# A change to a kernel

A Trainium2 kernel in raw Bass. Each change is traced through the code before it is run; then its result is given, and at the end why.

## The inputs

From the reference program:

~~~python
kernel_name = 'mk_macaron_d1_jaxref_r8_e040f0'
~~~

The reference program's inputs, by name, type and shape:

~~~text
L0_attn_batch: float32 [32, 256, 128]
L0_attn_W_qkv: float32 [128, 384]
L0_attn_u_qkv: float32 [384]
L0_attn_sigma_qkv: float32 [1]
L0_attn_W_proj: float32 [128, 128]
L0_attn_u_proj: float32 [128]
L0_attn_sigma_proj: float32 [1]
L0_ffn_waff: float32 [8, 128]
L0_ffn_W1: float32 [8, 128, 512]
L0_ffn_b1: float32 [8, 512]
L0_ffn_W2: float32 [8, 512, 128]
L0_ffn_b2: float32 [8, 128]
L0_ffn_affinity_threshold: float32 []
~~~

## The kernel

This version passes the check below. Parts that the changes do not touch are left out, as marked.

~~~python
import numpy as np
import concourse.bass as bass
from concourse import mybir
from contextlib import ExitStack
F32 = mybir.dt.float32
BF16 = mybir.dt.bfloat16
I32 = mybir.dt.int32
ALU = mybir.AluOpType
ACT = mybir.ActivationFunctionType
AX = mybir.AxisListType
P = 128
D = 128
E, F = 8, 512
FC = F // P
B, S = 32, 256
TPB = S // P
T = B * S
NT = T // P
G = E + 1
NS = NT + G - 1
U = 8
BANK = 512
NSX = NS + U
XW = D + 4
H, HD = 16, 8
# ... lines 26 to 28 left out
def ds(start, n):
    return bass.ds(start, n)
class Mem:
# ... lines 32 to 34 left out
    def clear(self):
        if self.sems:
            for n in range(min(self.sems), max(self.sems) + 1):
                if n in self.sems and n - 1 not in self.sems:
                    end = n
                    while end in self.sems:
                        end += 1
                    self.nc.gpsimd.sem_clear(range(n, end))
            self.nc.all_engine_barrier()
    def sb(self, name, shape, dt=F32):
        return self.ctx.enter_context(self.nc.sbuf_tensor(name, shape, dt))
    def ps(self, name, shape, dt=F32):
        size = int(np.prod(shape[1:]))
        whole = self.ctx.enter_context(self.nc.psum_tensor(name, [P, -(-size // BANK) * BANK], dt))
        out = whole[:, 0:size]
        return out if len(shape) == 2 else out.rearrange("p (a b) -> p a b", a=shape[1])
    def sem(self, name):
        sem = self.ctx.enter_context(self.nc.semaphore(name))
        self.sems.append(sem.num)
        return sem
class Steps:
    def __init__(self, engine, sem):
        self.engine, self.sem, self.n = engine, sem, 0
    def step(self, ins):
        self.n += 1
        ins.then_inc(self.sem, 1)
        self.engine.wait_ge(self.sem, self.n)
def preamble(nc, m, io, c):
    ctx = ExitStack()
    with ctx:
# ... lines 65 to 73 stand in the diff
        const_rows = t.sb("const_rows", [G, D])
        rest_rows = t.sb("rest_rows", [G, D])
        const_parts = t.sb("const_parts", [G, 3, D], BF16)
        w_raw, u_row = t.sb("w_raw", [P, 4 * D]), t.sb("u_row", [P, 4 * D])
        sig = t.sb("sig", [P, 2])
        prod = t.sb("prod", [P, 4 * D])
        u2 = t.sb("u2", [P, 4 * D])
        v_bc = [t.sb(f"v_bc{w}", [P, P]) for w in range(2)]
        col = t.sb("col", [P, 16])
        sq = t.sb("sq", [P, E])
        half = t.sb("half", [P, E])
        mhalf = t.sb("mhalf", [P, 2])
        iota_i = t.sb("iota_i", [P, P], I32)
        part_i = t.sb("part_i", [P, 1], I32)
        tile_i = t.sb("tile_i", [P, NT], I32)
        down_i = t.sb("down_i", [P, E], I32)
        pm = [t.ps(f"pre{i}", [P, 512]) for i in range(8)]
        w_in, w_ffn, parts_out = t.sem("w_in"), t.sem("w_ffn"), t.sem("parts_out")
# ... lines 92 to 109 stand in the diff
                (u_row[:, parts[0]], io["uqkv"].partition_broadcast(P)),
                (u_row[:, parts[1]], io["uproj"].partition_broadcast(P)),
                (sig[:, 0:1], io["sqkv"].partition_broadcast(P)),
                (sig[:, 1:2], io["sproj"].partition_broadcast(P)),
                (c.thr[:, :], io["thr"].partition_broadcast(P)),
            ]:
                sp.dma_start(dst, src).then_inc(w_in, 16)
# ... lines 117 to 131 stand in the diff
            g = nc.gpsimd
            for n, eye in enumerate((c.ident, c.identb)):
                g.memset(eye[:, :], 0.0).then_inc(made, 1)
                pool.wait_ge(made, n + 1)
                g.affine_select(out=eye[:, :], in_=eye[:, :], compare_op=ALU.not_equal, fill=1.0,
                                base=0, pattern=[[-1, P]], channel_multiplier=1).then_inc(early, 1)
            g.memset(c.ones[:, :], 1.0).then_inc(early, 1)
            g.memset(half[:, :], 0.5).then_inc(early, 1)
            g.memset(mhalf[:, :], -0.5).then_inc(early, 1)
            g.iota(iota_i[:, :], pattern=[[1, P]], base=0, channel_multiplier=0).then_inc(ints, 1)
            g.iota(part_i[:, :], pattern=[[0, 1]], base=0, channel_multiplier=1).then_inc(ints, 1)
            g.iota(tile_i[:, :], pattern=[[1, NT]], base=1, channel_multiplier=0).then_inc(ints, 1)
            g.iota(down_i[:, :], pattern=[[-1, E]], base=E, channel_multiplier=0).then_inc(ints, 1)
            g.memset(c.onesb[:, :], 1.0).then_inc(made, 1)
            g.memset(c.tri[:, :], 1.0).then_inc(made, 1)
            g.memset(c.tie[:, :, :], 0.0).then_inc(made, 1)
# ... lines 148 to 160 stand in the diff
                            base=0, pattern=[[-P, TPB], [1, S]], channel_multiplier=-1).then_inc(made, 1)
            g.affine_select(out=c.mask[:, :, :], in_=c.mask[:, :, :], compare_op=ALU.is_ge, fill=-3e38,
                            base=0, pattern=[[0, 4], [-1, P]], channel_multiplier=1).then_inc(made, 1)
            pool.wait_ge(early, 5)
            pool.wait_ge(powask, 1)
            g.tensor_tensor(c.wnorm[:, :], sq[:, :], half[:, :], ALU.pow).then_inc(pows, 1)
            for n in range(2):
                pool.wait_ge(powask, n + 2)
                g.tensor_tensor(col[:, 8 + 2 * n:10 + 2 * n], col[:, 4:6], mhalf[:, :], ALU.pow).then_inc(pows, 1)
        @blk.scalar
        def _(act):
            act.wait_ge(b1_t, 1)
# ... lines 173 to 178 stand in the diff
            pe.wait_ge(early, 5)
            nc.tensor.transpose(pm[0][:, 0:E * FC], b1_chunks[:, :], c.ident[0:E * FC, 0:E * FC]).then_inc(b1_t, 1)
            nc.tensor.transpose(pm[1][:, 0:E], waff_n[:, :], c.ident[0:E, 0:E]).then_inc(small_t, 1)
            pe.wait_ge(ask, 1)
            nc.tensor.matmul(pm[1][:, 16:16 + E], c.ones[:, :], sq[:, :], start=True, stop=True).then_inc(told, 1)
            pe.wait_ge(ask, 2)
            nc.tensor.matmul(pm[4][:, 0:2], c.ones[:, :], col[:, 2:4], start=True, stop=True).then_inc(told, 1)
            pe.wait_ge(ask, 3)
            for w in range(2):
                last = nc.tensor.matmul(pm[5][:, parts[w]], v_bc[w][:, :], w_raw[:, parts[w]], start=True, stop=True)
            last.then_inc(told, 1)
            pe.wait_ge(ask, 4)
            nc.tensor.matmul(pm[4][:, 0:2], c.ones[:, :], col[:, 2:4], start=True, stop=True).then_inc(told, 1)
            pe.wait_ge(b1_g, 1)
            pe.wait_ge(w_ffn, 32)
            for n in range(E * FC):
                last = nc.tensor.matmul(pm[2][0:E, 0:D], gelu_b1[:, n * E:(n + 1) * E], c.w2[:, n // FC, n % FC, :],
                                        start=(n == 0), stop=(n == E * FC - 1))
            last.then_inc(k_done, 1)
            pe.wait_ge(ask, 5)
            nc.tensor.matmul(pm[3][0:G, 0:D], c.ones[0:E, 0:G], b2_rows[:, :], start=True, stop=True).then_inc(told, 1)
        @blk.vector
        def _(dve):
# ... lines 202 to 220 stand in the diff
            dve.wait_ge(told, 1)
            v.tensor_copy(sq[:, :], pm[1][:, 16:16 + E]).then_inc(powask, 1)
            dve.wait_ge(pows, 1)
            dve.wait_ge(early, 5)
            s.step(v.tensor_tensor(prod[:, :], w_raw[:, :], u_row[:, :], ALU.mult))
            for w in range(2):
                s.step(v.tensor_reduce(col[:, w:w + 1], prod[:, parts[w]], axis=AX.X, op=ALU.add))
            v.tensor_tensor(col[:, 2:4], col[:, 0:2], col[:, 0:2], ALU.mult).then_inc(ask, 1)
            dve.wait_ge(told, 2)
            v.tensor_copy(col[:, 4:6], pm[4][:, 0:2]).then_inc(powask, 1)
            dve.wait_ge(pows, 2)
            s.step(v.tensor_tensor(col[:, 0:2], col[:, 0:2], col[:, 8:10], ALU.mult))
            s.step(v.tensor_scalar(v_bc[0][:, :], c.ones[:, :], col[:, 0:1], None, ALU.mult))
            v.tensor_scalar(v_bc[1][:, :], c.ones[:, :], col[:, 1:2], None, ALU.mult).then_inc(ask, 1)
            dve.wait_ge(told, 3)
            s.step(v.tensor_copy(u2[:, :], pm[5][:, :]))
            s.step(v.tensor_tensor(prod[:, :], u2[:, :], u2[:, :], ALU.mult))
            s.step(v.tensor_reduce(col[:, 4:5], prod[:, parts[0]], axis=AX.X, op=ALU.add))
            v.tensor_reduce(col[:, 5:6], prod[:, parts[1]], axis=AX.X, op=ALU.add).then_inc(powask, 1)
# ... lines 240 to 243 left out
            v.tensor_tensor(col[:, 2:4], col[:, 6:8], col[:, 0:2], ALU.mult).then_inc(ask, 1)
# ... lines 245 to 258 left out
            v.tensor_tensor(b2_rows[:, :], b2_rows[:, :], own_rows[0:E, :], ALU.add).then_inc(ask, 1)
            dve.wait_ge(told, 5)
            s.step(v.tensor_tensor(const_rows[:, :], pm[3][0:G, 0:D], own_rows[:, :], ALU.subtract))
            for r in range(3):
                rows = const_rows if r == 0 else rest_rows
                s.step(v.tensor_copy(const_parts[:, r, :], rows[:, :]))
                v.tensor_tensor(rest_rows[:, :], rows[:, :], const_parts[:, r, :], ALU.subtract).then_inc(const_split, 1)
                dve.wait_ge(const_split, r + 1)
def token_stats(nc, m, io, c, x_dram):
    ctx = ExitStack()
    with ctx:
        t = Mem(nc, ctx)
        TS = 4
        NB = NT // TS
        NX = 4
        x_row = [t.sb(f"ts_x{k}", [P, TS, XW]) for k in range(NX)]
# ... lines 275 to 277 left out
        xn = [t.sb(f"ts_xn{k}", [P, TS, D]) for k in range(2)]
        xn_t = [t.sb(f"ts_xnt{k}", [P, TS * P]) for k in range(2)]
        p_t = [t.ps(f"ts_pt{k}", [P, TS * P]) for k in range(2)]
        p_n = [t.ps(f"ts_pn{k}", [P, TS, E]) for k in range(2)]
        x_in = [t.sem(f"ts_in{k}") for k in range(NX)]
        x_out = [t.sem(f"ts_out{k}") for k in range(NX)]
        pad, bn_done, mv_done, var_done, rstd, xnorm_done, xn_done, tr, tr_out, num, num_out = (
            t.sem(f"ts_{n}") for n in "pad bn mv var rstd xnorm xn tr tro num numo".split())
        passed = t.sem("ts_passed")
        blk = ctx.enter_context(nc.Block())
        x_v = x_dram.rearrange("(b k p) d -> p b k d", k=TS, p=P)
        row_v = io["rows"].rearrange("(b k p) w -> p b k w", k=TS, p=P)
        def wait(eng, s, n):
            if not isinstance(n, int) or n > 0:
                eng.wait_ge(s, n)
# ... lines 293 to 301 left out
        def _(sp):
            def load(b, k, first, last):
                if not isinstance(b, int) or b >= NX:
                    sp.wait_ge(x_out[k], (b - k) * (16 // NX))
                    sp.sem_inc(passed, 1)
                    sp.wait_ge(xn_done, (b - (NX - 1)) * TS)
                    sp.sem_inc(passed, 1)
                    sp.wait_ge(xnorm_done, b - (NX - 1))
                    sp.sem_inc(passed, 1)
                sp.dma_start(x_row[k][:, :, 0:D], x_v[:, ds(b, 1), :, :]).then_inc(x_in[k], 16)
            run(sp, load)
        @blk.gpsimd
        def _(pool):
            g = nc.gpsimd
            g.memset(powers[:, :, 0:1], -0.5).then_inc(pad, 1)
            g.memset(powers[:, :, 1:2], 0.5).then_inc(pad, 1)
            for k in range(NX):
                g.memset(x_row[k][:, :, D + 3:XW], 0.0).then_inc(pad, 1)
            pool.wait_ge(pad, NX + 2)
            def roots(b, k, first, last):
                pool.wait_ge(var_done, b + 1)
                g.tensor_tensor(x_row[k][:, :, D + 1:D + 3], vare[:, k % 2, :, :], powers[:, :, :], ALU.pow).then_inc(rstd, 1)
                pool.wait_ge(rstd, b + 1)
                g.tensor_tensor(c.xnorm[:, ds(b * TS, TS)], x_row[k][:, :, D + 1], x_row[k][:, :, D + 2], ALU.mult).then_inc(xnorm_done, 1)
            run(pool, roots)
        @blk.scalar
        def _(act):
            act.wait_ge(pad, NX + 2)
            def numbers(b, k):
                act.wait_ge(num, b + 1)
                nc.scalar.activation(c.num[:, ds(b * TS, TS), :], p_n[k % 2][:, :, :], ACT.Copy).then_inc(num_out, 1)
            def step(b, k, first, last):
                act.wait_ge(rstd, b + 1)
                act.dma_start(row_v[:, ds(b, 1), :, :], x_row[k][:, :, :]).then_inc(x_out[k], 16)
                act.wait_ge(tr, b * TS + TS)
                nc.scalar.activation(xn_t[k % 2][:, :], p_t[k % 2][:, :], ACT.Copy).then_inc(tr_out, 1)
                if not first:
                    numbers(b - 1, (k - 1) % NX)
                if last:
                    numbers(b, k)
            run(act, step)
            for k in range(NX):
                act.wait_ge(x_out[k], 16 * (NB // NX))
        @blk.vector
        def _(dve):
            v = nc.vector
            def stats(b, k):
                q = k % 2
                dve.wait_ge(x_in[k], b * (16 // NX) + (16 - k * (16 // NX)))
                for j in range(TS):
                    v.bn_stats(bn[:, q, j, :], x_row[k][:, j, 0:D]).then_inc(bn_done, 1)
                dve.wait_ge(bn_done, b * TS + TS)
                dve.sem_inc(passed, 1)
                for j in range(TS):
                    v.bn_aggr(x_row[k][:, j, D:D + 2], bn[:, q, j, :]).then_inc(mv_done, 1)
                dve.wait_ge(mv_done, b * TS + TS)
                v.tensor_copy(vare[:, q, :, 1], x_row[k][:, :, D + 1])
                v.tensor_scalar(vare[:, q, :, 0], x_row[k][:, :, D + 1], LN_EPS, None, ALU.add).then_inc(var_done, 1)
            def norm(b, k):
                dve.wait_ge(rstd, b + 1)
                wait(dve, tr, (b - 1) * TS)
                for j in range(TS):
                    v.tensor_scalar(xn[k % 2][:, j, :], x_row[k][:, j, 0:D], x_row[k][:, j, D:D + 1],
                                    x_row[k][:, j, D + 1:D + 2], ALU.subtract, ALU.mult).then_inc(xn_done, 1)
            def step(b, k, first, last):
                if first:
                    stats(b, k)
                if not last:
                    stats(b + 1, (k + 1) % NX)
                norm(b, k)
            run(dve, step)
        @blk.tensor
        def _(pe):
            def project(b, k):
                q = k % 2
                pe.wait_ge(tr_out, b + 1)
                wait(pe, num_out, b - 1)
                for j in range(TS):
                    last = nc.tensor.matmul(p_n[q][:, j, :], xn_t[q][:, j * P:(j + 1) * P], c.waff_t[:, :],
                                            start=True, stop=True)
                last.then_inc(num, 1)
            def step(b, k, first, last):
                q = k % 2
                for j in range(TS):
                    pe.wait_ge(xn_done, b * TS + (j + 1))
                    nc.tensor.transpose(p_t[q][:, j * P:(j + 1) * P], xn[q][:, j, :], c.ident[:, :]).then_inc(tr, 1)
                if not first:
                    project(b - 1, (k - 1) % NX)
                if last:
                    project(b, k)
            run(pe, step)
def consts(nc, m):
    class C:
        pass
    c = C()
    c.ident, c.ones = m.sb("ident", [P, P]), m.sb("ones", [P, P])
    c.identb, c.onesb, c.tri = (m.sb(n, [P, P], BF16) for n in ("identb", "onesb", "tri"))
    c.tie = m.sb("tie", [P, TPB, S])
# ... lines 400 to 406 stand in the diff
    c.num, c.xnorm = m.sb("num", [P, NT, E]), m.sb("xnorm", [P, NT])
    c.gidx, c.sidx = m.sb("gidx", [P, NSX], I32), m.sb("sidx", [P, NSX], I32)
    c.eid = m.sb("eid", [1, NSX], I32)
    return c
def route(nc, m, c, tag):
    ctx = ExitStack()
    with ctx:
        t = Mem(nc, ctx)
        def sb(name, shape, dt=F32):
            return t.sb(f"{tag}_{name}", shape, dt)
        def sem(name):
            return t.sem(f"{tag}_{name}")
        GT = G * NT
        den = sb("den", [P, NT, E])
        AHEAD = 2 * TPB
        both = sb("both", [P, NT + AHEAD, 2 * E])
        aff, hot = both[:, 0:NT, 0:E], both[:, 0:NT, E:2 * E]
        amax, wmax, weight = sb("amax", [P, NT]), sb("wmax", [P, NT]), sb("weight", [P, NT, E])
        cell = sb("cell", [P, 8])
# ... lines 426 to 435 left out
        NR = 4
# ... lines 437 to 446 left out
        vs, made = sem("vs"), sem("made")
        sum_ask, sum_got, e_ask, e_got = sem("sum_ask"), sem("sum_got"), sem("e_ask"), sem("e_got")
        hot_done, cut, tr, tr_out, row_b, ranked = (sem(n) for n in ("hot", "cut", "tr", "tro", "rowb", "ranked"))
        taken_done, counted, copied = sem("taken_done"), sem("counted"), sem("copied")
        s_done, onehot, put, inv = (sem(n) for n in ("s_done", "onehot", "put", "inv"))
        blk = ctx.enter_context(nc.Block())
# ... lines 453 to 455 left out
        def _(pool):
            nc.gpsimd.memset(both[:, NT:NT + AHEAD, :], 0.0).then_inc(made, 1)
            for k in range(2):
                nc.gpsimd.memset(batch_t[k][:, :], 0.0).then_inc(made, 1)
            nc.gpsimd.memset(zero[:, :], 0.0).then_inc(made, 1)
            nc.gpsimd.memset(one_row[:, :], 1.0).then_inc(made, 1)
            nc.gpsimd.memset(c.gidx[:, NS:NSX], 0).then_inc(made, 1)
            nc.gpsimd.memset(c.sidx[:, NS:NSX], 0).then_inc(made, 1)
        @blk.scalar
        def _(act):
            act.wait_ge(e_ask, 1)
            nc.scalar.activation(cell[:, 2:3], cell[:, 1:2], ACT.Exp, scale=-1.0).then_inc(e_got, 1)
            act.wait_ge(hot_done, 1)
            act.wait_ge(made, 7)
            for b in range(2):
                nc.scalar.activation(batch_s[b][:, :, :], both[:, b * TPB:(b + 1) * TPB, :], ACT.Copy).then_inc(cut, 1)
            with act.Fori(0, B // 2) as i:
                for k in range(2):
                    b = i * 2 + k
                    act.wait_ge(tr, b * 4 + 4)
                    act.wait_ge(row_b, b + 1)
                    nc.scalar.activation(batch_t[k][0:E, :], ps_t[k][0:E, :], ACT.Copy).then_inc(tr_out, 1)
                    nc.scalar.activation(batch_s[k][:, :, :], both[:, ds(b * TPB + 2 * TPB, TPB), :], ACT.Copy).then_inc(cut, 1)
        @blk.tensor
        def _(pe):
# ... lines 481 to 490 left out
            with pe.Fori(0, B // 2) as i:
                for k in range(2):
# ... lines 493 to 496 left out
                    for j in range(TPB):
                        last = nc.tensor.matmul(ps_b[k][:, j, :], batch_t[k][:, S + j * P:S + (j + 1) * P],
# ... lines 499 to 517 left out
        def _(dve):
# ... lines 519 to 551 left out
            v.tensor_tensor(taken[:, 0:E, :].rearrange("p e t -> p t e"), hot, bc(kept[:, :], full, 2), ALU.mult).then_inc(taken_done, 1)
            v.tensor_scalar(taken[:, E, :], kept[:, :], -1.0, 1.0, ALU.mult, ALU.add).then_inc(taken_done, 1)
            dve.wait_ge(made, 7)
# ... lines 555 to 583 left out
            with dve.Fori(0, NT // NR // 2) as i:
                for k in range(2):
# ... lines 586 to 588 left out
                    dve.wait_ge(put, n * NR + NR)
# ... lines 590 to 592 left out
                    v.tensor_scalar(at_t[k][:, :, 1, :], at_s[k][:, :, :], c.part[:, :], None, ALU.mult)
                    v.tensor_tensor(at_t[k][:, :, 0, :], at_s[k][:, :, :], bc(c.tile1[:, ds(n * NR, NR)], grid, 2),
                                    ALU.mult).then_inc(onehot, 1)
            s.step(v.tensor_scalar(eid_f[0][:, :], c.iota[:, 0:NSX], tile_end[:, 0:1], None, ALU.is_ge))
            for g in range(1, E):
                s.step(v.scalar_tensor_tensor(eid_f[g % 2][:, :], c.iota[:, 0:NSX], tile_end[:, g:g + 1],
                                              eid_f[(g - 1) % 2][:, :], ALU.is_ge, ALU.add))
            s.step(v.tensor_copy(c.eid[:, :], eid_f[(E - 1) % 2][0:1, :]))
            dve.wait_ge(inv, 1)
            s.step(v.tensor_scalar(lo[:, :], ps_inv[:, NS:2 * NS], float(-P), None, ALU.add))
            s.step(v.scalar_tensor_tensor(src[:, :], ps_inv[:, 0:NS], float(P), lo[:, :], ALU.mult, ALU.add))
            s.step(v.tensor_scalar(gsrc[:, :], src[:, :], 0.0, None, ALU.max))
            s.step(v.tensor_copy(c.gidx[:, 0:NS], gsrc[:, :]))
            s.step(v.tensor_scalar(away[:, :], src[:, :], 0.0, float(4 * T), ALU.is_lt, ALU.mult))
            s.step(v.tensor_tensor(away[:, :], away[:, :], src[:, :], ALU.add))
            s.step(v.tensor_copy(c.sidx[:, 0:NS], away[:, :]))
def experts(nc, m, io, c, tag, y_dram):
    ctx = ExitStack()
    with ctx:
# ... lines 612 to 763 stand in the diff
        t = Mem(nc, ctx)
        sb = lambda n, s, dt=F32: t.sb(f"at_{n}", s, dt)
        sem = lambda n: t.sem(f"at_{n}")
        two = lambda n, s, dt=F32: [sb(f"{n}{k}", s, dt) for k in range(2)]
        HP = H // 2
        PER_CG = 4
        NP = 12
        NQ = 4
        RING = 12
        LAG = 4
        ROWS = 96
# ... lines 775 to 777 left out
        xa, xr, x2 = two("xa", [P, TPB, D + 2]), two("xr", [P, TPB, D]), two("x2", [P, TPB, XW])
        bn, vare = two("bn", [P, TPB, 6]), two("vare", [P, TPB])
        bn2, vare2 = two("bn2", [P, TPB, 6]), two("vare2", [P, TPB, 2])
        xn, xt = two("xn", [P, TPB, D]), two("xt", [P, S])
# ... lines 782 to 793 left out
        pm = [t.ps(f"at_pm{k}", [P, 2 * S]) for k in range(2)]
# ... lines 795 to 797 left out
        xa_in, xr_in, row_out = ([sem(f"{n}{k}") for k in range(2)] for n in ("xa_in", "xr_in", "row_out"))
        qk_in, m_in = ([sem(f"{n}{k}") for k in range(NQ)] for n in ("qk_in", "m_in"))
        part_out = [sem(f"part_out{k}") for k in range(2)]
        (zeroed, picked, selected, mv1, bnd1, var1, rstd1, xn_done, xt_tr, xt_out, qk_mm, a_done, r_done, b_done, part_done,
         v_mm, v_out, pre_done, maxed, cuts, mp_done, mt_tr, mt_out, main_done, exped, masked, pv_done, ot_out,
         otr, rd, on_done, ont_tr, ont_out, proj_mm, x2_done, bnd2, mv2, var2, rstd2, xn2_done, x2t_tr, x2t_out, num_mm,
         num_out) = (sem(n) for n in (
# ... lines 805 to 808 left out
        xnorm_done, kb_zero = sem("xnorm"), sem("kb_zero")
        passed = sem("passed")
        NZ = NQ * 3 + 2 + 3
        blk = ctx.enter_context(nc.Block())
        x_v = x_dram.rearrange("(b k p) d -> p b k d", k=TPB, p=P)
        row_v = io["rows"].rearrange("(b k p) w -> p b k w", k=TPB, p=P)
        def wait(eng, s, n, most=None):
            if isinstance(n, int):
                n = n if most is None else min(n, most)
                if n <= 0:
                    return
            eng.wait_ge(s, n)
# ... lines 821 to 837 left out
        def _(sp):
            sp.wait_ge(zeroed, NZ)
            def turn(b, k, has):
# ... lines 841 to 846 left out
                if has(3):
# ... lines 848 to 860 left out
                    for r in range(2):
                        for row, size in ((0, 24), (24, 16), (40, 8)):
                            to, q0, k0 = 48 * r + row, 48 * r, 48 * (r + 1) - size
# ... lines 864 to 872 left out
        def _(pool):
# ... lines 874 to 887 left out
            g.affine_select(out=pick[:, :, :], in_=pick[:, :, :], compare_op=ALU.not_equal, fill=-1.0,
                            base=-ROWS, pattern=[[-1, 2], [-2, 3]], channel_multiplier=1).then_inc(picked, 1)
            def turn(b, k, has):
                for u in range(NP):
                    if has(0):
# ... lines 893 to 896 left out
                        g.affine_select(out=tile, in_=tile, compare_op=ALU.is_ge, fill=0.0, base=0,
                                        pattern=[[0, n], [1, P]], channel_multiplier=-1).then_inc(masked, 1)
# ... lines 899 to 927 left out
        def _(act):
            a = nc.scalar
            act.wait_ge(zeroed, NZ)
            def turn(b, k, has):
# ... lines 932 to 982 left out
        def _(pe):
            te = nc.tensor
            pe.wait_ge(zeroed, NZ)
            def turn(b, k, has):
# ... lines 987 to 1002 left out
                def scores_by_key(u):
# ... lines 1004 to 1010 left out
                    if w < 2:
                        for i in range(2):
                            last = te.matmul(out[:, i * S:(i + 1) * S], kb[s][:, g + 2 * w + i, r, 0:P], qs[s][:, g + 2 * w + i, :],
                                             start=True, stop=True)
                    else:
                        for j in range(4):
                            last = te.matmul(out[:, j * P:(j + 1) * P], kb[s][:, g + j, r, P:S],
                                             qs[s][:, g + j, P:S], start=True, stop=True)
                    last.then_inc(main_done, 1)
                def times_v(n, s, quad):
# ... lines 1021 to 1026 left out
                    for w in range(3):
                        src = pt[3 * quad + w]
                        for i in range(2 if w < 2 else 4):
                            j = 2 * w + i if w < 2 else i
                            cols = S if w < 2 else P
                            at = 32 * (8 * half + 2 * j + r) - 16 * r
                            last = te.matmul(out[32 * j:32 * j + 32, (half + 1) * S - cols:(half + 1) * S],
# ... lines 1034 to 1036 left out
                def small(u):
# ... lines 1038 to 1052 left out
                    if u == 3 and has(-2):
                        wait(pe, x2t_out, b - 1)
                        for j in range(TPB):
                            last = te.matmul(mi[1][:, j * E:(j + 1) * E], x2t[k % 2][:, j * P:(j + 1) * P], c.waff_t[:, :],
                                             start=True, stop=True)
                        last.then_inc(num_mm, 1)
                    if u == 4 and has(3):
                        wait(pe, r_done, b + 4)
                        for j in range(TPB):
                            last = te.matmul(mi[0][:, j * D:(j + 1) * D], xt[(k + 1) % 2][:, j * P:(j + 1) * P], c.wv[:, :],
                                             start=True, stop=True)
                        last.then_inc(v_mm, 1)
                    if u == 5 and has(-1):
                        wait(pe, ot_out, b)
                        wait(pe, num_out, b - 1)
                        for j in range(TPB):
                            for half in range(2):
                                at = (2 * j + half) * P
                                last = te.transpose(mi[1][:, at:at + P], ot[(k - 1) % 2][:, half, j * P:(j + 1) * P], c.ident[:, :])
                        last.then_inc(otr, 1)
                    if u == 7 and has(-1):
                        wait(pe, on_done, b)
                        for j in range(TPB):
                            last = te.transpose(mi[1][:, j * P:(j + 1) * P], on[(k - 1) % 2][:, j, :], c.ident[:, :])
                        last.then_inc(ont_tr, 1)
                    if u == 7 and has(1):
# ... lines 1079 to 1081 left out
                        for j in range(TPB):
                            last = te.transpose(mi[0].bitcast(BF16)[0:3 * H, j * P:(j + 1) * P],
# ... lines 1084 to 1181 left out
        io["rows"] = nc.dram_tensor("rows", (T, XW), F32, kind="Internal").ap()
# ... lines 1183 to 1205 left out
def kernel(**inputs):
# ... lines 1207 to 1209 left out
    arrays, io = {}, {}
    for short, (name, shape) in _INS.items():
        a = np.ascontiguousarray(inputs[name]).reshape(shape)
        arrays[f"in_{short}_dram"] = a
        io[short] = nc.dram_tensor(f"in_{short}_dram", shape, mybir.dt.from_np(a.dtype), kind="ExternalInput").ap()
# ... lines 1215 to 1218 left out
~~~

## The check

Each version is built for the chip and then run in the instruction-level simulator with its race detector on. The run must end, and the outputs must be finite and agree with the reference within bounds. A version can fail by a data race, a semaphore race, a deadlock, NaN or inf, wrong values, a read of memory that it has not written, or a refusal by the build. The simulator fills memory that was never written with NaN and refuses most reads of bytes that still belong to an earlier tile.

## Change 1, to the kernel above

~~~diff
--- before.py
+++ after.py
@@ -65,9 +65,6 @@
         t = Mem(nc, ctx)
         waff_n = t.sb("waff_n", [E, D])
         b1_chunks = t.sb("b1_chunks", [E * FC, P])
-        b1_rows = t.sb("b1_rows", [E, F])
-        b1_rest = t.sb("b1_rest", [E, F])
-        b1_parts = t.sb("b1_parts", [E, 3, F], BF16)
         gelu_b1 = t.sb("gelu_b1", [P, E * (E * FC + 1)])
         own_rows = t.sb("own_rows", [G, D])
         b2_rows = t.sb("b2_rows", [E, D])
@@ -92,18 +89,17 @@
         made, ints = t.sem("made"), t.sem("ints")
         early, filled, small_t = t.sem("early"), t.sem("filled"), t.sem("small_t")
         b1_t, b1_g, k_done = t.sem("b1_t"), t.sem("b1_g"), t.sem("k_done")
-        b1_split, const_split = t.sem("b1_split"), t.sem("const_split")
+        b1_kept, const_split = t.sem("b1_kept"), t.sem("const_split")
         pows, powask = t.sem("pows"), t.sem("powask")
         ask, told, vstep = t.sem("ask"), t.sem("told"), t.sem("vstep")
         blk = ctx.enter_context(nc.Block())
-        N_SMALL = 11
+        N_SMALL = 10
         parts = (slice(0, 3 * D), slice(3 * D, 4 * D))
         @blk.sync
         def _(sp):
             for dst, src in [
                 (waff_n[:, :], io["waff"]),
                 (b1_chunks[:, :], io["b1"].rearrange("e (c p) -> (e c) p", p=P)),
-                (b1_rows[:, :], io["b1"]),
                 (b2_rows[:, :], io["b2"]),
                 (w_raw[:, parts[0]], io["wqkv"]),
                 (w_raw[:, parts[1]], io["wproj"]),
@@ -117,15 +113,10 @@
             sp.dma_start(c.w2[:, 0:E, :, :], io["w2"].rearrange("e (c p) d -> p e c d", p=P)).then_inc(w_ffn, 16)
             sp.dma_start(c.w1[:, 0:E, :], io["w1"].rearrange("e d f -> d e f")).then_inc(w_ffn, 16)
             sp.wait_ge(filled, 3)
-            sp.wait_ge(b1_split, 3)
-            for f in range(FC):
-                for r in range(3):
-                    sp.dma_start(c.b1s[3 * f + r:3 * f + r + 1, 0:E, :],
-                                 b1_parts[:, r, f * P:(f + 1) * P].unsqueeze(1)).then_inc(parts_out, 16)
             sp.wait_ge(const_split, 3)
             for r in range(3):
                 sp.dma_start(c.cst[r:r + 1, :, :], const_parts[:, r, :].unsqueeze(1)).then_inc(parts_out, 16)
-            sp.wait_ge(parts_out, 16 * 3 * (FC + 1))
+            sp.wait_ge(parts_out, 16 * 3)
             sp.wait_ge(w_ffn, 32)
         @blk.gpsimd
         def _(pool):
@@ -148,13 +139,7 @@
             g.memset(c.mask[:, :, :], 0.0).then_inc(made, 1)
             g.memset(c.w1[:, E, :], 0.0).then_inc(made, 1)
             g.memset(c.w2[:, E, :, :], 0.0).then_inc(made, 1)
-            g.memset(c.chunk[:, :, :], 1.0).then_inc(made, 1)
-            pool.wait_ge(made, 9)
-            g.affine_select(out=c.chunk[:, :, :], in_=c.chunk[:, :, :], compare_op=ALU.is_ge, fill=0.0,
-                            base=0, pattern=[[-3, FC], [0, P]], channel_multiplier=1).then_inc(made, 1)
-            pool.wait_ge(made, 10)
-            g.affine_select(out=c.chunk[:, :, :], in_=c.chunk[:, :, :], compare_op=ALU.is_ge, fill=0.0,
-                            base=2, pattern=[[3, FC], [0, P]], channel_multiplier=-1).then_inc(made, 1)
+            pool.wait_ge(made, 8)
             g.affine_select(out=c.tri[:, :], in_=c.tri[:, :], compare_op=ALU.is_gt, fill=0.0,
                             base=0, pattern=[[1, P]], channel_multiplier=-1).then_inc(made, 1)
             g.affine_select(out=c.tie[:, :, :], in_=c.tie[:, :, :], compare_op=ALU.is_ge, fill=TIE,
@@ -173,6 +158,7 @@
             act.wait_ge(filled, 3)
             nc.scalar.activation(gelu_b1[:, :].rearrange("p (e w) -> p e w", e=E)[:, :, 0:E * FC:E],
                                  pm[0][:, 0:E * FC].rearrange("p (e f) -> p e f", e=E), ACT.Gelu).then_inc(b1_g, 1)
+            nc.scalar.activation(c.b1t[:, 0:E, :], pm[0][:, 0:E * FC].rearrange("p (e f) -> p e f", e=E), ACT.Copy).then_inc(b1_kept, 1)
         @blk.tensor
         def _(pe):
             pe.wait_ge(w_in, 16 * N_SMALL)
@@ -202,19 +188,13 @@
             v = nc.vector
             s = Steps(dve, vstep)
             v.memset(gelu_b1[:, :], 0.0).then_inc(filled, 1)
-            v.memset(c.b1s[:, :, :], 0.0).then_inc(filled, 1)
+            v.memset(c.b1t[:, E, :], 0.0).then_inc(filled, 1)
             v.memset(c.cst[:, :, :], 0.0).then_inc(filled, 1)
             dve.wait_ge(ints, 4)
             for dst, src in ((c.iota[:, :], iota_i[:, :]), (c.part[:, :], part_i[:, :]),
                              (c.tile1[:, :], tile_i[:, :]), (c.down[:, :], down_i[:, :])):
                 s.step(v.tensor_copy(dst, src))
             dve.wait_ge(w_in, 16 * N_SMALL)
-            for r in range(3):
-                s.step(v.tensor_copy(b1_parts[:, r, :], b1_rows[:, :] if r == 0 else b1_rest[:, :]))
-                b1_split_now = v.tensor_tensor(b1_rest[:, :], b1_rows[:, :] if r == 0 else b1_rest[:, :],
-                                               b1_parts[:, r, :], ALU.subtract)
-                b1_split_now.then_inc(b1_split, 1)
-                dve.wait_ge(b1_split, r + 1)
             dve.wait_ge(small_t, 1)
             s.step(v.tensor_copy(c.waff_t[:, :], pm[1][:, 0:E]))
             v.tensor_tensor(sq[:, :], c.waff_t[:, :], c.waff_t[:, :], ALU.mult).then_inc(ask, 1)
@@ -400,7 +380,7 @@
     c.mask = m.sb("mask", [P, 4, P], BF16)
     c.iota, c.part, c.tile1, c.down = m.sb("iota", [P, P]), m.sb("part", [P, 1]), m.sb("tile1", [P, NT]), m.sb("down", [P, E])
     c.w1, c.w2 = m.sb("w1", [P, G, F]), m.sb("w2", [P, G, FC, D])
-    c.b1s, c.chunk = m.sb("b1s", [P, G, P], BF16), m.sb("chunk", [P, FC, P], BF16)
+    c.b1t = m.sb("b1t", [P, G, FC])
     c.cst = m.sb("cst", [P, G, D], BF16)
     c.waff_t, c.wnorm, c.thr = m.sb("waff_t", [P, E]), m.sb("wnorm", [P, E]), m.sb("thr", [P, 1])
     c.wq, c.wk, c.wv, c.wproj = (m.sb(n, [P, D]) for n in ("wq", "wk", "wv", "wproj"))
@@ -612,152 +592,140 @@
         t = Mem(nc, ctx)
         def sem(name):
             return t.sem(f"{tag}_{name}")
-        OWN = 4
-        HU = U // 2
-        x_row = [t.sb(f"{tag}_x{k}", [P, XW]) for k in range(U)]
-        y_row = [t.sb(f"{tag}_y{k}", [P, D]) for k in range(U)]
-        gi, si = ([t.sb(f"{tag}_{n}{h}", [P, HU], I32) for h in range(2)] for n in ("gi", "si"))
-        xn = [t.sb(f"{tag}_xn{k}", [P, D]) for k in range(2)]
-        xn_t = [t.sb(f"{tag}_xnt{k}", [P, P]) for k in range(2)]
-        hid_t = [t.sb(f"{tag}_ht{k}", [P, FC, P]) for k in range(2)]
-        w1_own = [t.sb(f"{tag}_w1own{k}", [P, F]) for k in range(OWN)]
-        ps_x = [t.ps(f"{tag}_ps_x{k}", [P, P]) for k in range(2)]
-        ps_h = [t.ps(f"{tag}_ps_h{k}", [P, FC, P]) for k in range(2)]
-        ps_y = [t.ps(f"{tag}_ps_y{k}", [P, D]) for k in range(2)]
-        x_in = [sem(f"xin{k}") for k in range(U)]
-        y_out = [sem(f"yout{k}") for k in range(U)]
-        cell = sem("cell")
+        NU = NS // 2
+        NR, NN, NX, NB = 8, 8, 3, 4
+        NORM, TURN, FETCH, BEND = 4, 3, 4, 3
+        IDS = 8
+        x_row = [t.sb(f"{tag}_x{k}", [P, 2, XW]) for k in range(NR)]
+        y_row = [t.sb(f"{tag}_y{k}", [P, 2, D]) for k in range(NR)]
+        xn = [t.sb(f"{tag}_xn{k}", [P, D]) for k in range(NN)]
+        xn_t = [t.sb(f"{tag}_xnt{k}", [P, 2, P]) for k in range(NX)]
+        hid_t = [t.sb(f"{tag}_ht{k}", [P, FC, P]) for k in range(NB)]
+        w1_own = [t.sb(f"{tag}_w1own{k}", [P, F]) for k in range(NB)]
+        ps_x = [t.ps(f"{tag}_ps_x{k}", [P, 2, P]) for k in range(2)]
+        ps_y = [t.ps(f"{tag}_ps_y{k}", [P, 2, D]) for k in range(2)]
+        ps_h = [t.ps(f"{tag}_ps_h{k}", [P, FC, P]) for k in range(NB)]
+        x_in = [sem(f"xin{k}") for k in range(NR)]
+        y_out = [sem(f"yout{k}") for k in range(NR)]
         xn_done, x_tr, x_tr_out, up, gelu, down, y_done, w1_done = (
             sem(n) for n in ("xn", "xtr", "xtro", "up", "gelu", "down", "y", "w1"))
-        passed = sem("passed")
-        BOTH = 2
         blk = ctx.enter_context(nc.Block())
         rows = io["rows"]
-        def experts_of(eng, j, n):
-            _, e = nc.values_load_multi_w_load_instructions(c.eid[0:1, ds(j, n)], engines=[eng.engine], min_val=0, max_val=E)
+        def wait(eng, s, n):
+            if n > 0:
+                eng.wait_ge(s, n)
+        def experts_of(eng, j):
+            n = min(IDS, NS - j)
+            _, e = nc.values_load_multi_w_load_instructions(
+                c.eid[0:1, j:j + n], engines=[eng.engine], min_val=0, max_val=E,
+                skip_runtime_bounds_check_because="an id counts the experts, of E, that end at or before its tile: 0 to E")
             return e
+        @blk.gpsimd
+        def _(pool):
+            def gather(j):
+                s = (j // 2) % NR
+                pool.indirect_dma_start(x_row[s][:, j % 2, :], None, rows,
+                                        bass.IndirectOffsetOnAxis(ap=c.gidx[:, j:j + 1], axis=0)).then_inc(x_in[s], 16)
+            for j in range(2 * NR):
+                gather(j)
+            for j in range(NS):
+                s = (j // 2) % NR
+                if j % 2 == 0:
+                    pool.wait_ge(y_done, j // 2 + 1)
+                pool.indirect_dma_start(y_dram, bass.IndirectOffsetOnAxis(ap=c.sidx[:, j:j + 1], axis=0),
+                                        y_row[s][:, j % 2, :], None, bounds_check=T - 1, oob_is_err=False).then_inc(y_out[s], 16)
+                if j + 2 * NR < NS:
+                    gather(j + 2 * NR)
         @blk.sync
         def _(sp):
-            for k in range(U):
-                sp.wait_ge(y_out[k], 16 * (NS // U))
-        @blk.gpsimd
-        def _(pool):
-            g = nc.gpsimd
-            def gather(k):
-                pool.indirect_dma_start(x_row[k][:, :], None, rows,
-                                        bass.IndirectOffsetOnAxis(ap=gi[k // HU][:, k % HU:k % HU + 1], axis=0)).then_inc(x_in[k], 16)
-            for h in range(2):
-                g.tensor_copy(gi[h][:, :], c.gidx[:, h * HU:(h + 1) * HU]).then_inc(cell, 1)
-            pool.wait_ge(cell, 2)
-            for k in range(U):
-                gather(k)
-            with pool.Fori(0, NS // U) as i:
-                for h in range(2):
-                    for k in range(h * HU, (h + 1) * HU):
-                        pool.wait_ge(x_in[k], i * 16 + 16)
-                        pool.wait_ge(y_out[k], i * 16)
-                    pool.sem_inc(passed, 1)
-                    g.tensor_copy(gi[h][:, :], c.gidx[:, ds(i * U + (U + h * HU), HU)]).then_inc(cell, 1)
-                    g.tensor_copy(si[h][:, :], c.sidx[:, ds(i * U + h * HU, HU)]).then_inc(cell, 1)
-                    pool.wait_ge(cell, i * 4 + (2 * h + 4))
-                    pool.sem_inc(passed, 1)
-                    for k in range(h * HU, (h + 1) * HU):
-                        pool.wait_ge(y_done, i * U + (k + 1))
-                        pool.sem_inc(passed, 1)
-                        pool.indirect_dma_start(y_dram, bass.IndirectOffsetOnAxis(ap=si[h][:, k % HU:k % HU + 1], axis=0),
-                                                y_row[k][:, :], None, bounds_check=T - 1, oob_is_err=False).then_inc(y_out[k], 16)
-                        gather(k)
-            for k in range(U):
-                pool.wait_ge(x_in[k], 16 * (NS // U + 1))
+            for k in range(NR):
+                sp.wait_ge(y_out[k], 32 * len(range(k, NU, NR)))
         @blk.scalar
         def _(act):
             a = nc.scalar
-            def turn_x(j, k):
-                act.wait_ge(x_tr, j + 1)
+            def turn_x(i):
+                act.wait_ge(x_tr, 2 * i + 2)
+                wait(act, up, 2 * (i - NX) + 2)
+                a.activation(xn_t[i % NX][:, :, :], ps_x[i % 2], ACT.Copy).then_inc(x_tr_out, 1)
+            def bend(j, e):
                 act.wait_ge(up, j + 1)
-                a.activation(xn_t[k][:, :], ps_x[k][:, :], ACT.Copy).then_inc(x_tr_out, 1)
-            def bend(j, k):
-                act.wait_ge(up, j + (1 + BOTH))
-                act.wait_ge(down, j + 1)
-                a.activation(hid_t[k][:, :, :], ps_h[k][:, :, :], ACT.Gelu).then_inc(gelu, 1)
-            act.sem_inc(gelu, BOTH)
-            turn_x(0, 0)
-            turn_x(1, 1)
-            bend(0, 0)
-            with act.Fori(0, NS // U) as i:
-                for k in range(U):
-                    j = i * U + k
-                    turn_x(j + 2, k % 2)
-                    bend(j + 1, (k + 1) % 2)
+                wait(act, down, j - NB + 1)
+                for f in range(FC):
+                    last = a.activation(hid_t[j % NB][:, f, :], ps_h[j % NB][:, f, :], ACT.Gelu,
+                                        bias=c.b1t[:, ds(e, 1), f])
+                last.then_inc(gelu, 1)
+            for i in range(-TURN, NU):
+                if i + TURN < NU:
+                    turn_x(i + TURN)
+                for j in (2 * i + BEND, 2 * i + 1 + BEND):
+                    if 0 <= j < NS:
+                        if j % IDS == 0:
+                            e = experts_of(act, j)
+                        bend(j, e[j % IDS])
         @blk.tensor
         def _(pe):
             te = nc.tensor
-            def turn_x(j, k):
-                pe.wait_ge(xn_done, j + 1)
-                if not isinstance(j, int):
-                    pe.wait_ge(x_tr_out, j - 1)
-                te.transpose(ps_x[k][:, :], xn[k][:, :], c.ident[:, :]).then_inc(x_tr, 1)
-            def expand(j, k, s, e):
-                pe.wait_ge(x_tr_out, j + 1)
+            def turn_x(i):
+                wait(pe, x_tr_out, i - 1)
+                for j in (2 * i, 2 * i + 1):
+                    pe.wait_ge(xn_done, j + 1)
+                    te.transpose(ps_x[i % 2][:, j % 2, :], xn[j % NN][:, :], c.ident[:, :]).then_inc(x_tr, 1)
+            def expand(j):
+                pe.wait_ge(x_tr_out, j // 2 + 1)
+                pe.wait_ge(w1_done, j + 1)
+                wait(pe, gelu, j - NB + 1)
+                for f in range(FC):
+                    last = te.matmul(ps_h[j % NB][:, f, :], w1_own[j % NB][:, f * P:(f + 1) * P], xn_t[(j // 2) % NX][:, j % 2, :],
+                                     start=True, stop=True, skip_group_check=True)
+                last.then_inc(up, 1)
+            def contract(j, e):
+                out = ps_y[(j // 2) % 2][:, j % 2, :]
                 pe.wait_ge(gelu, j + 1)
-                pe.wait_ge(w1_done, j + 1)
-                te.matmul(ps_h[k][:, :, :].rearrange("p f s -> p (f s)"), c.b1s[:, ds(e, 1), :].rearrange("p a f -> p (a f)"),
-                          c.chunk[:, :, :].rearrange("p f s -> p (f s)"), start=True, stop=False, skip_group_check=True)
+                wait(pe, y_done, j // 2 - 1)
+                te.matmul(out, c.onesb[:, :], c.cst[:, ds(e, 1), :].rearrange("p a d -> p (a d)"), start=True, stop=False)
                 for f in range(FC):
-                    last = te.matmul(ps_h[k][:, f, :], w1_own[s][:, f * P:(f + 1) * P], xn_t[k][:, :],
-                                     start=False, stop=(f == FC - 1), skip_group_check=True)
-                last.then_inc(up, 1)
-            def contract(j, k, e):
-                pe.wait_ge(gelu, j + (1 + BOTH))
-                pe.wait_ge(y_done, j)
-                te.matmul(ps_y[k][:, :], c.onesb[:, :], c.cst[:, ds(e, 1), :].rearrange("p a d -> p (a d)"), start=True, stop=False)
-                for f in range(FC):
-                    last = te.matmul(ps_y[k][:, :], hid_t[k][:, f, :], c.w2[:, ds(e, 1), f, :].rearrange("p a d -> p (a d)"),
+                    last = te.matmul(out, hid_t[j % NB][:, f, :], c.w2[:, ds(e, 1), f, :].rearrange("p a d -> p (a d)"),
                                      start=False, stop=(f == FC - 1))
                 last.then_inc(down, 1)
-            pe.sem_inc(up, BOTH)
-            pe.sem_inc(down, BOTH)
-            turn_x(0, 0)
-            turn_x(1, 1)
-            expand(0, 0, 0, experts_of(pe, 0, 1)[0])
-            with pe.Fori(0, NS // U) as i:
-                for k in range(U):
-                    j = i * U + k
-                    own = experts_of(pe, j, 2) if k == 0 else (own[1], *experts_of(pe, j + 1, 1))
-                    turn_x(j + 2, k % 2)
-                    expand(j + 1, (k + 1) % 2, (k + 1) % OWN, own[1])
-                    contract(j, k % 2, own[0])
+            for i in range(-TURN, NU):
+                if i + TURN < NU:
+                    turn_x(i + TURN)
+                for j in (2 * i, 2 * i + 1):
+                    if 0 <= j + BEND < NS:
+                        expand(j + BEND)
+                    if j >= 0:
+                        if j % IDS == 0:
+                            e = experts_of(pe, j)
+                        contract(j, e[j % IDS])
         @blk.vector
         def _(dve):
             v = nc.vector
-            def norm(j, s, turn):
-                dve.wait_ge(x_in[s], turn * 16 + 16)
-                v.tensor_scalar(xn[s % 2][:, :], x_row[s][:, 0:D], x_row[s][:, D:D + 1], x_row[s][:, D + 1:D + 2],
+            def norm(j):
+                s = (j // 2) % NR
+                if j % 2 == 0:
+                    dve.wait_ge(x_in[s], 32 * (j // 2 // NR + 1))
+                wait(dve, x_tr, j - NN + 1)
+                x = x_row[s]
+                v.tensor_scalar(xn[j % NN][:, :], x[:, j % 2, 0:D], x[:, j % 2, D:D + 1], x[:, j % 2, D + 1:D + 2],
                                 ALU.subtract, ALU.mult).then_inc(xn_done, 1)
-            def fetch(j, s, e):
-                if not isinstance(j, int):
-                    dve.wait_ge(up, j + (1 + BOTH - OWN))
-                v.tensor_copy(w1_own[s][:, :], c.w1[:, ds(e, 1), :].rearrange("p a f -> p (a f)")).then_inc(w1_done, 1)
-            def finish(j, s, turn):
-                dve.wait_ge(down, j + (1 + BOTH))
-                dve.wait_ge(y_out[s], turn * 16)
-                v.scalar_tensor_tensor(y_row[s][:, :], ps_y[s % 2][:, :], 0.5, x_row[s][:, 0:D], ALU.mult, ALU.add).then_inc(y_done, 1)
-            norm(0, 0, 0)
-            norm(1, 1, 0)
-            e = experts_of(dve, 0, 2)
-            fetch(0, 0, e[0])
-            fetch(1, 1, e[1])
-            dve.wait_ge(x_tr, 1)
-            norm(2, 2, 0)
-            with dve.Fori(0, NS // U) as i:
-                for k in range(U):
-                    j = i * U + k
-                    if k % HU == 0:
-                        e = experts_of(dve, j + 2, HU)
-                    dve.wait_ge(x_tr, j + 2)
-                    norm(j + 3, (k + 3) % U, i if k + 3 < U else i + 1)
-                    fetch(j + 2, (k + 2) % OWN, e[k % HU])
-                    finish(j, k, i)
+            def fetch(j, e):
+                wait(dve, up, j - NB + 1)
+                v.tensor_copy(w1_own[j % NB][:, :], c.w1[:, ds(e, 1), :].rearrange("p a f -> p (a f)")).then_inc(w1_done, 1)
+            def finish(i):
+                s = i % NR
+                dve.wait_ge(down, 2 * i + 2)
+                wait(dve, y_out[s], 32 * (i // NR))
+                v.scalar_tensor_tensor(y_row[s][:, :, :], ps_y[i % 2], 0.5, x_row[s][:, :, 0:D], ALU.mult, ALU.add).then_inc(y_done, 1)
+            for i in range(-NORM, NU):
+                for j in (2 * i, 2 * i + 1):
+                    if j + 2 * NORM < NS:
+                        norm(j + 2 * NORM)
+                    if 0 <= j + FETCH < NS:
+                        if (j + FETCH) % IDS == 0:
+                            e = experts_of(dve, j + FETCH)
+                        fetch(j + FETCH, e[(j + FETCH) % IDS])
+                if i >= 0:
+                    finish(i)
 def attention(nc, m, io, c, x_dram):
     ctx = ExitStack()
     with ctx:
~~~

### Trace

1. Hunks in order.
 - Preamble buffers: `b1_rows`, `b1_rest` and `b1_parts` go.
 - Semaphores: `b1_split` becomes `b1_kept`, and `N_SMALL` goes 11 to 10.
 - SP: the twelve `c.b1s` DMAs go, and the `parts_out` target becomes 48.
 - Pool: `c.chunk` and its two selects go, and the wait becomes `made` 8.
 - ACT: a new Copy from `pm[0]` to `c.b1t[:, 0:E, :]`.
 - DVE: a memset of `c.b1t[:, E, :]` replaces that of `c.b1s`, and the split loop goes.
 - `consts`: `b1t` [P, 9, 4] F32 replaces `b1s` and `chunk`.
 - `experts`: fully unrolled; pairs of tiles in `x_row`, `y_row`, `xn_t`, `ps_x`, `ps_y`; rings 8/8/3/4; bias through ACT; index columns used directly; `cell` and `passed` gone.

2. Preamble counts. The input list is now waff, b1_chunks, b2, wqkv, wproj, uqkv, uproj, sqkv, sproj, thr: ten DMAs, 160, which equals `16 * N_SMALL`. Output DMAs on `parts_out` are three, 48, as waited. `filled` still gets three increments. `made` after the memsets: two identities, onesb, tri, tie, mask, w1, w2 = 8, so `pool.wait_ge(made, 8)` covers every buffer the following selects rewrite in place. The counts close.

3. Who writes `c.b1t`? `pm[0]` holds the transpose of `b1_chunks`, whose row is e*4+c, so column e*4+f on partition p is b1[e, f*128+p]. The Copy views it "p (e f) -> p e f", giving `b1t[p, e, f]`. Slot 8 is zero from DVE and is disjoint from 0:E. ACT has waited on `b1_t` 1 and `filled` 3. All nine slots are written.

4. Nobody waits on `b1_kept`. Could the Copy still read `pm[0]` when the next phase writes that bank? Within the preamble the printed PE lines use banks 1 to 5 afterwards, not 0. At the phase boundary, token_stats likewise leaves its last `num_out` (ACT reading `p_n`) and last `xnorm_done` unwaited, so phase exit must order outstanding compute before reuse; the exit lines of `Mem` are partly left out, though `clear` has `all_engine_barrier()`. The reader of `b1t` is ACT itself, in a later phase. No fault shows.

5. Sizes. NT = 64, NS = 72, NU = 36. PSUM in `experts`: `ps_x` 256 fp32 rounds to one bank, twice; `ps_y` the same, twice; `ps_h` 512 fp32, four times. Total 8 banks, and the preamble also takes 8, so no persistent bank exists. SBUF in `experts` goes from about 22.7 to 40.2 KB while constants shrink about 3 KB; the printed large constants (`w1` and `w2`, 18 KB each) leave ample space.

6. Gathers. Pool issues j = 0..15, filling slots 0..7, both halves. At j = 0 it waits `y_done` 1, scatters 0, then gathers 16 into `x_row[0][:, 0, :]`. Is anything still reading it? `finish(0)` reads both halves and increments `y_done`; the norms of 0 and 1 precede it through `down`. Both gathers of a pair share `x_in[s]`, and DVE waits 32, then 64: 32 needs both full counts, and the next pair is issued only after that wait. So early engine completions of a later DMA cannot fill the earlier count. Last: j = 70, i = 35, slot 3, wait 32*5 = 160; slot 3 has pairs 3, 11, 19, 27, 35, ten gathers, 160. Closed.

7. Scatters. `finish(8)` waits `y_out[0]` 32, both scatters of pair 0. The final SP wait is 160 for k < 4 and 128 otherwise, matching five or four pairs. Scatter reads `y_row` after `y_done` i+1; odd j follows on the same sequencer. Index columns come from `c.gidx` and `c.sidx`, written in `route` by `s.step` instructions that wait on themselves. Closed.

8. Rings.
 - `xn`: norm j waits `x_tr` j-7, the transpose of j-8.
 - `ps_x`: PE turn i waits `x_tr_out` i-1, the copy of i-2; ACT waits 2i+2, so both transposes are finished before it touches the bank.
 - `xn_t`: ACT turn i waits `up` 2i-4, both expands of i-3.
 - `w1_own`: fetch j waits `up` j-3.
 - `ps_h`: expand j waits `gelu` j-3, incremented on the last of four in-order activations.
 - `hid_t`: bend j waits `down` j-3.
 - `ps_y`: contract of pair i waits `y_done` i-1, the finish of i-2.

 Each is exactly the previous owner of the slot, and no engine pair meets in one bank.

9. Accumulation. Expand issues four `start=True` matmuls into one bank. The Trainium skill's PSUM page says the flag clears bits over the bank, not data, and each quarter is written once, so quarters survive. In `ps_y`, would the odd tile's start clear the even tile's bits mid-group? PE runs contract(2i), expand(2i+4), contract(2i+1); the even group has ended. The data stays. Closed.

10. Deadlock, first trips. DVE i = -4 norms 0, 1; i = -3 norms 2, 3; i = -2 norms 4, 5 and fetches 0. PE i = -3 turns pair 0; i = -2 turns pair 1, expands 0. ACT i = -3 copies pair 0; i = -2 copies pair 1, bends 0. PE i = -1: turn 2 needs `x_tr_out` 1, expands 1 and 2 need fetches of DVE i = -1. All produced earlier.

11. Middle trip i = 10. DVE: norm 28 needs `x_tr` 21 (PE i = 7) and gather 28, issued after scatter 12, `y_done` 7. Fetch 24 needs `up` 21, expand 20, PE i = 8. `finish(10)` needs `down` 22. PE i = 10: turn 13 needs norms 26, 27 (DVE i = 9) and copy 11 (ACT i = 8); expand 23 and 24 need fetches placed before `finish(10)`; contract 21 needs bend 21, ACT i = 9, which needs expand 21, PE i = 9. ACT i = 9 bends 22 with `down` 19, contract 18, the first contract of PE i = 9. Every wait points backwards. The last trip only drops work: turns stop at 35, expands and fetches at 71. No cycle.

12. Expert ids. PE loads at contract j % 8 = 0, ACT at bend j, DVE at fetch j; 72 is a multiple of 8, each first use is j = 0, and each load follows the last use of the old eight. Id 8 meets zero `w1`, `w2`, `b1t`. How registers are allotted to the nine loads is not shown, nor is the loader's new keyword.

13. New bias operand: `c.b1t[:, ds(e, 1), f]` is [P, 1] F32 in SBUF at a register offset. The Trainium skill's ScalarE page gives `func(scale * in + bias)` with a [128,1] pointer operand. Output partition p of chunk f is unit f*128+p, from `w1_own[:, f*P:(f+1)*P]`, matching step 3. It replaces the bf16-split bias product in fp32, so values hold. Whether a register offset is accepted there, the Trainium skill does not say; it remains the main build risk.

14. Weighing: counts, rings, banks and schedule all close. The riskiest new access is the pair reuse of `x_row` by gather j+16, closed by `pool.wait_ge(y_done, j // 2 + 1)`. The residual doubt is a build refusal over the register-offset bias or register use. The forecast is a pass.

Verdict before the run: it passes the check (chance of passing: 77 in 100).

### Result

The version passed the check. It also gave the right result on a Trainium2 chip.

## Why change 1 passed

A near version failed with a data race:

~~~text
PsumBankConflict: PSUM bank conflict (core 0): PE WRITE(e1_ps_x0) and the earlier Activation READ(e1_ps_x0) both use PSUM bank 0, partitions 0-31, and nothing orders them: the earlier instruction is Activation instruction #118 and engine PE is only synchronized with Activation instructions through #117.
Prior Instruction I-2183 : ACT Activation wait:S[e1_xtr]>=1 out=[dt.float32@e1_xnt0_set:[[128, 128], [1, 128]]] in=[dt.float32@e1_ps_x0_set:[[512, 128], [1, 128]], 0, 1, 0] func=ActivationFunctionType.Copy  update:S[e1_xtro]++1
[cut]
~~~

From that version to this one:

~~~diff
--- before.py
+++ after.py
@@ -593,18 +593,17 @@
         def sem(name):
             return t.sem(f"{tag}_{name}")
-        NR, NN, NB = 16, 6, 4
-        NORM, FETCH, TURN, BEND = 8, 4, 5, 3
+        NU = NS // 2
+        NR, NN, NX, NB = 8, 8, 3, 4
+        NORM, TURN, FETCH, BEND = 4, 3, 4, 3
         IDS = 8
-        x_row = [t.sb(f"{tag}_x{k}", [P, XW]) for k in range(NR)]
-        y_row = [t.sb(f"{tag}_y{k}", [P, D]) for k in range(NR)]
+        x_row = [t.sb(f"{tag}_x{k}", [P, 2, XW]) for k in range(NR)]
+        y_row = [t.sb(f"{tag}_y{k}", [P, 2, D]) for k in range(NR)]
         xn = [t.sb(f"{tag}_xn{k}", [P, D]) for k in range(NN)]
-        xn_t = [t.sb(f"{tag}_xnt{k}", [P, P]) for k in range(NB)]
+        xn_t = [t.sb(f"{tag}_xnt{k}", [P, 2, P]) for k in range(NX)]
         hid_t = [t.sb(f"{tag}_ht{k}", [P, FC, P]) for k in range(NB)]
         w1_own = [t.sb(f"{tag}_w1own{k}", [P, F]) for k in range(NB)]
-        bank_x = [t.ps(f"{tag}_ps_x{k}", [P, 2, P]) for k in range(2)]
-        bank_y = [t.ps(f"{tag}_ps_y{k}", [P, 2, D]) for k in range(2)]
+        ps_x = [t.ps(f"{tag}_ps_x{k}", [P, 2, P]) for k in range(2)]
+        ps_y = [t.ps(f"{tag}_ps_y{k}", [P, 2, D]) for k in range(2)]
         ps_h = [t.ps(f"{tag}_ps_h{k}", [P, FC, P]) for k in range(NB)]
-        ps_x = [bank_x[k % 2][:, k // 2, :] for k in range(NB)]
-        ps_y = [bank_y[k % 2][:, k // 2, :] for k in range(NB)]
         x_in = [sem(f"xin{k}") for k in range(NR)]
         y_out = [sem(f"yout{k}") for k in range(NR)]
@@ -622,31 +621,31 @@
                 skip_runtime_bounds_check_because="an id counts the experts, of E, that end at or before its tile: 0 to E")
             return e
-        def leads(lead):
-            return range(-lead, NS)
         @blk.gpsimd
         def _(pool):
             def gather(j):
-                wait(pool, y_done, j - NR + 1)
-                pool.indirect_dma_start(x_row[j % NR][:, :], None, rows,
-                                        bass.IndirectOffsetOnAxis(ap=c.gidx[:, j:j + 1], axis=0)).then_inc(x_in[j % NR], 16)
-            for j in range(NR):
+                s = (j // 2) % NR
+                pool.indirect_dma_start(x_row[s][:, j % 2, :], None, rows,
+                                        bass.IndirectOffsetOnAxis(ap=c.gidx[:, j:j + 1], axis=0)).then_inc(x_in[s], 16)
+            for j in range(2 * NR):
                 gather(j)
             for j in range(NS):
-                pool.wait_ge(y_done, j + 1)
+                s = (j // 2) % NR
+                if j % 2 == 0:
+                    pool.wait_ge(y_done, j // 2 + 1)
                 pool.indirect_dma_start(y_dram, bass.IndirectOffsetOnAxis(ap=c.sidx[:, j:j + 1], axis=0),
-                                        y_row[j % NR][:, :], None, bounds_check=T - 1, oob_is_err=False).then_inc(y_out[j % NR], 16)
-                if j + NR < NS:
-                    gather(j + NR)
+                                        y_row[s][:, j % 2, :], None, bounds_check=T - 1, oob_is_err=False).then_inc(y_out[s], 16)
+                if j + 2 * NR < NS:
+                    gather(j + 2 * NR)
         @blk.sync
         def _(sp):
             for k in range(NR):
-                sp.wait_ge(y_out[k], 16 * len(range(k, NS, NR)))
+                sp.wait_ge(y_out[k], 32 * len(range(k, NU, NR)))
         @blk.scalar
         def _(act):
             a = nc.scalar
-            def turn_x(j):
-                act.wait_ge(x_tr, j + 1)
-                wait(act, up, j - NB + 1)
-                a.activation(xn_t[j % NB][:, :], ps_x[j % NB], ACT.Copy).then_inc(x_tr_out, 1)
+            def turn_x(i):
+                act.wait_ge(x_tr, 2 * i + 2)
+                wait(act, up, 2 * (i - NX) + 2)
+                a.activation(xn_t[i % NX][:, :, :], ps_x[i % 2], ACT.Copy).then_inc(x_tr_out, 1)
             def bend(j, e):
                 act.wait_ge(up, j + 1)
@@ -656,71 +655,76 @@
                                         bias=c.b1t[:, ds(e, 1), f])
                 last.then_inc(gelu, 1)
-            for j in leads(TURN):
-                if j + TURN < NS:
-                    turn_x(j + TURN)
-                n = j + BEND
-                if 0 <= n < NS:
-                    if n % IDS == 0:
-                        e = experts_of(act, n)
-                    bend(n, e[n % IDS])
+            for i in range(-TURN, NU):
+                if i + TURN < NU:
+                    turn_x(i + TURN)
+                for j in (2 * i + BEND, 2 * i + 1 + BEND):
+                    if 0 <= j < NS:
+                        if j % IDS == 0:
+                            e = experts_of(act, j)
+                        bend(j, e[j % IDS])
         @blk.tensor
         def _(pe):
             te = nc.tensor
-            def turn_x(j):
-                pe.wait_ge(xn_done, j + 1)
-                wait(pe, x_tr_out, j - NB + 1)
-                te.transpose(ps_x[j % NB], xn[j % NN][:, :], c.ident[:, :]).then_inc(x_tr, 1)
+            def turn_x(i):
+                wait(pe, x_tr_out, i - 1)
+                for j in (2 * i, 2 * i + 1):
+                    pe.wait_ge(xn_done, j + 1)
+                    te.transpose(ps_x[i % 2][:, j % 2, :], xn[j % NN][:, :], c.ident[:, :]).then_inc(x_tr, 1)
             def expand(j):
-                pe.wait_ge(x_tr_out, j + 1)
+                pe.wait_ge(x_tr_out, j // 2 + 1)
                 pe.wait_ge(w1_done, j + 1)
                 wait(pe, gelu, j - NB + 1)
                 for f in range(FC):
-                    last = te.matmul(ps_h[j % NB][:, f, :], w1_own[j % NB][:, f * P:(f + 1) * P], xn_t[j % NB][:, :],
+                    last = te.matmul(ps_h[j % NB][:, f, :], w1_own[j % NB][:, f * P:(f + 1) * P], xn_t[(j // 2) % NX][:, j % 2, :],
                                      start=True, stop=True, skip_group_check=True)
                 last.then_inc(up, 1)
             def contract(j, e):
+                out = ps_y[(j // 2) % 2][:, j % 2, :]
                 pe.wait_ge(gelu, j + 1)
-                wait(pe, y_done, j - NB + 1)
-                te.matmul(ps_y[j % NB], c.onesb[:, :], c.cst[:, ds(e, 1), :].rearrange("p a d -> p (a d)"), start=True, stop=False)
+                wait(pe, y_done, j // 2 - 1)
+                te.matmul(out, c.onesb[:, :], c.cst[:, ds(e, 1), :].rearrange("p a d -> p (a d)"), start=True, stop=False)
                 for f in range(FC):
-                    last = te.matmul(ps_y[j % NB], hid_t[j % NB][:, f, :], c.w2[:, ds(e, 1), f, :].rearrange("p a d -> p (a d)"),
+                    last = te.matmul(out, hid_t[j % NB][:, f, :], c.w2[:, ds(e, 1), f, :].rearrange("p a d -> p (a d)"),
                                      start=False, stop=(f == FC - 1))
                 last.then_inc(down, 1)
-            for j in leads(TURN):
-                if j + TURN < NS:
-                    turn_x(j + TURN)
-                if 0 <= j + BEND < NS:
-                    expand(j + BEND)
-                if j >= 0:
-                    if j % IDS == 0:
-                        e = experts_of(pe, j)
-                    contract(j, e[j % IDS])
+            for i in range(-TURN, NU):
+                if i + TURN < NU:
+                    turn_x(i + TURN)
+                for j in (2 * i, 2 * i + 1):
+                    if 0 <= j + BEND < NS:
+                        expand(j + BEND)
+                    if j >= 0:
+                        if j % IDS == 0:
+                            e = experts_of(pe, j)
+                        contract(j, e[j % IDS])
         @blk.vector
         def _(dve):
             v = nc.vector
             def norm(j):
-                s = j % NR
-                dve.wait_ge(x_in[s], 16 * (j // NR + 1))
+                s = (j // 2) % NR
+                if j % 2 == 0:
+                    dve.wait_ge(x_in[s], 32 * (j // 2 // NR + 1))
                 wait(dve, x_tr, j - NN + 1)
-                v.tensor_scalar(xn[j % NN][:, :], x_row[s][:, 0:D], x_row[s][:, D:D + 1], x_row[s][:, D + 1:D + 2],
+                x = x_row[s]
+                v.tensor_scalar(xn[j % NN][:, :], x[:, j % 2, 0:D], x[:, j % 2, D:D + 1], x[:, j % 2, D + 1:D + 2],
                                 ALU.subtract, ALU.mult).then_inc(xn_done, 1)
             def fetch(j, e):
                 wait(dve, up, j - NB + 1)
                 v.tensor_copy(w1_own[j % NB][:, :], c.w1[:, ds(e, 1), :].rearrange("p a f -> p (a f)")).then_inc(w1_done, 1)
-            def finish(j):
-                s = j % NR
-                dve.wait_ge(down, j + 1)
-                wait(dve, y_out[s], 16 * (j // NR))
-                v.scalar_tensor_tensor(y_row[s][:, :], ps_y[j % NB], 0.5, x_row[s][:, 0:D], ALU.mult, ALU.add).then_inc(y_done, 1)
-            for j in leads(NORM):
-                if j + NORM < NS:
-                    norm(j + NORM)
-                n = j + FETCH
-                if 0 <= n < NS:
-                    if n % IDS == 0:
-                        e = experts_of(dve, n)
-                    fetch(n, e[n % IDS])
-                if j >= 0:
-                    finish(j)
+            def finish(i):
+                s = i % NR
+                dve.wait_ge(down, 2 * i + 2)
+                wait(dve, y_out[s], 32 * (i // NR))
+                v.scalar_tensor_tensor(y_row[s][:, :, :], ps_y[i % 2], 0.5, x_row[s][:, :, 0:D], ALU.mult, ALU.add).then_inc(y_done, 1)
+            for i in range(-NORM, NU):
+                for j in (2 * i, 2 * i + 1):
+                    if j + 2 * NORM < NS:
+                        norm(j + 2 * NORM)
+                    if 0 <= j + FETCH < NS:
+                        if (j + FETCH) % IDS == 0:
+                            e = experts_of(dve, j + FETCH)
+                        fetch(j + FETCH, e[(j + FETCH) % IDS])
+                if i >= 0:
+                    finish(i)
 def attention(nc, m, io, c, x_dram):
     ctx = ExitStack()
~~~

The place most easily broken is `ps_x`, where PE writes a bank that ACT reads. The PSUM page's rule decides it: engines must be kept apart by bank × quadrant, not by address.

In this version tiles 2i and 2i+1 fill the two halves of `ps_x[i % 2]`. Before both transposes PE runs `wait(pe, x_tr_out, i - 1)`, which covers the copy of pair i-2, the bank's previous owner. ACT copies only after `act.wait_ge(x_tr, 2 * i + 2)`, when both halves are written.

The near version used `bank_x[k % 2][:, k // 2, :]`, so tiles j and j+2 shared a bank, yet PE's `wait(pe, x_tr_out, j - NB + 1)` covered only tile j-4. For j = 2 the count is -1, so no wait is issued. The message shows the ACT read after `S[e1_xtr]>=1`, which fits the copy of tile 0; the PE write is likely the transpose of tile 2 into the other half of bank 0. The message does not number that write.

`ps_y` had the same layout there: `wait(pe, y_done, j - NB + 1)` did not itself cover tile j-2's finish. The `w1_done` wait of expand j+3, which PE runs just before contract j, orders that finish except for the last three tiles, where no expand is left. No run shows that pair. Now `wait(pe, y_done, j // 2 - 1)` covers pair i-2, and `finish` waits for `down` 2i+2.

The trace in hindsight. The forecast was right. Step 8 decided it: turn i waits for the copy of i-2, and ACT "waits 2i+2, so both transposes are finished before it touches the bank". Recounted, step 10 has a slip: with `FETCH` at 4, DVE i = -2 fetches 0 and 1, not 0 alone, so expand 1 needs a fetch of DVE i = -2 and only expand 2 needs one of i = -1. Its conclusion stands, since the missing fetch comes earlier than the step said.

Step 14 ranked the `x_row` reuse as riskiest; the near run failed at `ps_x`, which step 8 had already closed.

Step 4 leaned on partly left-out lines of `Mem` for the phase exit, and step 12 left register allotment open. The build and run settle that the register-offset bias of step 13, the loader keyword and the nine loads are accepted. The chip run gave the right result as well.

To carry over. When tiles are regrouped into shared PSUM banks, check each wait against the last access by another engine to the whole bank × quadrant, not just to the slice being reused; also check that the reader waits for every write into that bank × quadrant that does not itself wait for the read.
